# A change to a kernel

A Trainium2 kernel in raw Bass. Each change is traced through the code before it is run; then its result is given, and at the end why.

## The kernel

This version passes the check below.

~~~python
from contextlib import ExitStack
import concourse.bass as bass
from concourse import mybir
from concourse.alu_op_type import AluOpType as ALU
F32 = mybir.dt.float32
F32R = mybir.dt.float32r
I32 = mybir.dt.int32
ACT = mybir.ActivationFunctionType
P = 128
QUAD = 32
RING = 3
WARM_UP = 16
EXTRA_TURNS = 2
ACT_TILES = 1
class Plan:
    EARLY = 8
    LATE = ((2, 0), (2, 1))
    ROWS = 1000
    def __init__(self, table_rows, tiles):
        small = [f for f, rows in enumerate(table_rows) if rows == self.ROWS]
        self.by_product = small[:self.EARLY + len(self.LATE)]
        self.first = [0] * self.EARLY + [first for first, _ in self.LATE]
        assert len(self.by_product) == len(self.first)
        assert [p for _, p in self.LATE] == sorted(p for _, p in self.LATE)
        always = [f for f in range(len(table_rows)) if f not in self.by_product]
        n_by_first = sorted(range(len(self.first)), key=lambda n: -self.first[n])
        tables = always + [self.by_product[n] for n in n_by_first]
        self.slots = [0] + [1 + f for f in tables]
        self.slot = [1 + tables.index(f) for f in self.by_product]
        self.gathered = [tables[:len(always) + sum(first > t for first in self.first)] for t in range(tiles)]
        self.n = len(self.slots)
        self.steps = (self.n - 1) // 2
        assert self.n % 2 == 1
        self.per_block = next(f for f in range(self.n, 0, -1) if self.n % f == 0 and f * self.steps <= P)
        self.blocks = self.n // self.per_block
    def pair_row(self, f, g):
        a, b = sorted((self.slots[f], self.slots[g]))
        return P + a * self.n - a * (a + 1) // 2 + (b - a - 1)
def build_tower(nc, plan, dense_t, gather_ids, product_ids, tables, w_pairs, W_top1, W_top2,
                b1_cols, b2_cols, w3_cols, out):
    D, B = dense_t.shape
    N1, N2 = W_top2.shape
    NT = B // P
    NE, NP = plan.EARLY, len(plan.by_product)
    NG = [len(tables_of_tile) for tables_of_tile in plan.gathered]
    row_at = [sum(NG[:t]) for t in range(NT + 1)]
    NV = plan.n
    K, FB, NBLK = plan.steps, plan.per_block, plan.blocks
    PB = FB * K
    KR = next(k for k in range(P, 0, -1) if plan.ROWS % k == 0)
    KT = plan.ROWS // KR
    KV = KT - ACT_TILES
    PER_BANK = 512 // P
    cuts = [list(range(0, n, PER_BANK)) + [n] for n in NG]
    if cuts[-1][-1] - cuts[-1][-2] > 1:
        cuts[-1].insert(-1, NG[-1] - 1)
    NB = [len(c) - 1 for c in cuts]
    C1, C2 = N1 // P, N2 // P
    HALF = QUAD // 2
    assert ACT_TILES >= 1 and D == P and NV <= QUAD and KT * KR == plan.ROWS and HALF * NV <= 512 and C1 == 4
    assert plan.per_block - 1 + K < NV
    assert NT % 2 == 0 and NT >= 4
    turns = [[("turn", t, k) for k in range(NB[t])] for t in range(NT)]
    early = []
    ahead = [item for tile in turns for item in tile][:NB[0] + EXTRA_TURNS]
    for n in range(NE):
        early.append(("lookup", n))
        if n >= 1 and ahead:
            early.append(ahead.pop(0))
    early += ahead
    late = [[NE + x for x, (_, phase) in enumerate(plan.LATE) if phase == t] for t in range(NT)]
    def steps(t):
        left = [item for item in turns[t + 1] if item not in early] if t + 1 < NT else []
        made = [("lookup", n) for n in late[t]]
        before, until = (3, 4) if t == 0 else (1, 3)
        return left[:before], [("pairs", t, 0), ("pairs", t, 1)] + left[before:until], made + left[until:]
    order = list(early)
    for t in range(NT):
        for part in steps(t):
            order += part
    banks = [m % 4 if m < len(early) else m % 2 for m in range(len(order))]
    emptied = [max([x for x in range(m) if banks[x] == banks[m]], default=-1) + 1 for m in range(len(order))]
    def looked_up(n):
        return order.index(("lookup", n)) + 1
    def vectors(t):
        needed = [("turn", t, NB[t] - 1)] + [("lookup", n) for n in range(NP) if plan.first[n] <= t]
        return max(order.index(item) for item in needed) + 1
    def paired(t, part):
        return order.index(("pairs", t, part)) + 1
    parts = [range(0, 1), range(1, NBLK)]
    with ExitStack() as ctx:
        def sb(name, shape, dt=F32):
            return ctx.enter_context(nc.sbuf_tensor(name, shape, dt))
        def ps(name, shape):
            return ctx.enter_context(nc.psum_tensor(name, shape, F32))
        def sem(name):
            return ctx.enter_context(nc.semaphore(name))
        ids_g = sb("ids_g", [P, row_at[NT]], I32)
        ids_p = sb("ids_p", [KR, RING, B], I32)
        raw = sb("raw", [KR, RING, KT * D])
        high = sb("high", [KR, RING, KT * D], F32R)
        low = sb("low", [KR, RING, KT * D], F32R)
        onehot = sb("onehot", [KR, 2 * KT, B], F32R)
        row_int = sb("row_int", [P, KT], I32)
        row_no = sb("row_no", [P, KT])
        minus_row_no = sb("minus_row_no", [P, KT])
        distance = sb("distance", [KR, B])
        ident = sb("ident", [P, P])
        rows = sb("rows", [P, row_at[NT], D])
        dense = sb("dense", [D, B])
        vecs = sb("vecs", [D, B, NV])
        grid = sb("grid", [P, 2, NV + K, QUAD])
        packed = sb("packed", [P, 2, NBLK * PB])
        pairs = sb("pairs", [PB, 2, NBLK, P])
        wp = sb("wp", [PB, NBLK, N1])
        wd_ab = sb("wd_ab", [D, 2, N1])
        w2 = sb("w2", [P, C1, N2])
        w3 = sb("w3", [P, C2])
        b1 = sb("b1", [P, C1])
        b2 = sb("b2", [P, C2])
        h1 = sb("h1", [P, 2, C1, P])
        h2 = sb("h2", [P, 2, C2, P])
        y = sb("y", [1, B])
        turned = [ps(f"turned{k}", [P, 512]) for k in range(2)]
        gram = [ps(f"gram{k}", [P, 2, 512]) for k in range(2)]
        topA = ps("topA", [P, 512])
        topB = ps("topB", [P, 512])
        bank = [(turned + [topA, topB])[k] for k in banks]
        ids_g_in = sem("ids_g_in")
        table_in = [sem(f"table_in{n}") for n in range(NP)]
        dense_in = sem("dense_in")
        wp_in = sem("wp_in")
        wd_in = sem("wd_in")
        small_in = sem("small_in")
        rows_in = [[sem(f"rows_in{t}_{k}") for k in range(NB[t])] for t in range(NT)]
        out_done = sem("out_done")
        ident_zeroed = sem("ident_zeroed")
        gram_zeroed = sem("gram_zeroed")
        ident_ready = sem("ident_ready")
        iota_done = sem("iota_done")
        row_no_ready = sem("row_no_ready")
        high_ready = sem("high_ready")
        low_ready = sem("low_ready")
        onehot_dve = sem("onehot_dve")
        onehot_act = sem("onehot_act")
        distance_ready = sem("distance_ready")
        hot_used = sem("hot_used")
        bank_full = sem("bank_full")
        bank_copied = sem("bank_copied")
        dense_ready = sem("dense_ready")
        gram_ready = sem("gram_ready")
        grid_turned = sem("grid_turned")
        grid_ready = sem("grid_ready")
        packed_ready = sem("packed_ready")
        l1a = sem("l1a")
        l1b = sem("l1b")
        h1a_ready = sem("h1a_ready")
        h1b_ready = sem("h1b_ready")
        l2_done = sem("l2_done")
        h2_ready = sem("h2_ready")
        l3_done = sem("l3_done")
        y_ready = sem("y_ready")
        block = ctx.enter_context(nc.Block())
        @block.sync
        def _(sp):
            def table(n):
                if n >= RING:
                    sp.wait_ge(low_ready, n - RING + 1)
                    sp.wait_ge(onehot_dve, (n - RING + 1) * KV)
                    sp.wait_ge(onehot_act, (n - RING + 1) * ACT_TILES)
                sp.dma_start(raw[:, n % RING, :], tables[plan.by_product[n]].rearrange(
                    "(p k) d -> p (k d)", k=KT)).then_inc(table_in[n], 16)
                sp.dma_start(ids_p[:, n % RING, :], product_ids[n:n + 1, :].to_broadcast([KR, B])).then_inc(table_in[n], 16)
            def load_weights():
                sp.dma_start(wp[:, :, :], w_pairs).then_inc(wp_in, 16)
                sp.dma_start(w2[:, :, :], W_top2.rearrange("(c p) n -> p c n", p=P)).then_inc(small_in, 16)
                sp.dma_start(w3[:, :], w3_cols).then_inc(small_in, 16)
                sp.dma_start(b1[:, :], b1_cols).then_inc(small_in, 16)
                sp.dma_start(b2[:, :], b2_cols).then_inc(small_in, 16)
            sp.dma_start(ids_g[:, :], gather_ids).then_inc(ids_g_in, 16)
            for n in range(NE):
                table(n)
            sp.dma_start(dense[:, :], dense_t).then_inc(dense_in, 16)
            sp.dma_start(wd_ab[:, 0, :], W_top1[0:D, :]).then_inc(wd_in, 16)
            sp.dma_start(wd_ab[:, 1, :], W_top1[W_top1.shape[0] - D:, :]).then_inc(wd_in, 16)
            load_weights()
            for n in range(NE, NP):
                table(n)
            sp.wait_ge(y_ready, NT - 1)
            sp.dma_start(out, y[:, :]).then_inc(out_done, 16)
            sp.wait_ge(out_done, 16)
        @block.gpsimd
        def _(pool):
            pool.iota(row_int[:, :], pattern=[[1, KT]], base=0, channel_multiplier=KT).then_inc(iota_done, 1)
            pool.memset(ident[:, :], 0.0).then_inc(ident_zeroed, 1)
            pool.wait_ge(ident_zeroed, 1)
            pool.affine_select(out=ident[:, :], in_=ident[:, :], compare_op=ALU.not_equal, fill=1.0, base=0,
                               pattern=[[-1, P]], channel_multiplier=1).then_inc(ident_ready, 1)
            pool.wait_ge(ids_g_in, 16)
            for t in range(NT):
                for k in range(NB[t]):
                    for s in range(cuts[t][k], cuts[t][k + 1]):
                        at = row_at[t] + s
                        pool.indirect_dma_start(
                            rows[:, at, :], None, tables[plan.gathered[t][s]],
                            bass.IndirectOffsetOnAxis(ap=ids_g[:, at:at + 1], axis=0),
                        ).then_inc(rows_in[t][k], 16)
        @block.scalar
        def _(act):
            def split_high(n):
                act.wait_ge(table_in[n], 32)
                if n >= RING:
                    act.wait_ge(bank_full, looked_up(n - RING))
                act.activation(high[:, n % RING, :], raw[:, n % RING, :], ACT.Copy).then_inc(high_ready, 1)
            def compare(n):
                first = P * plan.first[n]
                if n >= 2:
                    act.wait_ge(bank_full, looked_up(n - 2))
                for x in range(ACT_TILES):
                    made = n * ACT_TILES + x
                    k = KV + x
                    if made:
                        act.wait_ge(onehot_act, made)
                    act.activation(distance[:, first:B], ids_p[:, n % RING, first:B], ACT.Abs,
                                   bias=minus_row_no[0:KR, k:k + 1]).then_inc(distance_ready, 1)
                    act.wait_ge(distance_ready, made + 1)
                    act.activation(onehot[:, (n % 2) * KT + k, first:B], distance[:, first:B], ACT.Relu,
                                   bias=1.0, scale=-1.0).then_inc(onehot_act, 1)
            copied = [0]
            def copy_bank(item):
                m = copied[0]
                copied[0] += 1
                act.wait_ge(bank_full, m + 1)
                if item[0] == "lookup":
                    first = P * plan.first[item[1]]
                    dst, src = vecs[:, first:B, plan.slot[item[1]]], bank[m][:, first:B]
                elif item[0] == "pairs":
                    _, t, part = item
                    ks = parts[part]
                    if t >= 2 and part == 0:
                        act.wait_ge(l1b, t - 1)
                    dst = pairs[:, t % 2, ks.start:ks.stop, :]
                    src = bank[m][0:PB, 0:len(ks) * P].rearrange("p (k b) -> p k b", b=P)
                else:
                    _, t, k = item
                    s, n = cuts[t][k], cuts[t][k + 1] - cuts[t][k]
                    dst = vecs[:, t * P:(t + 1) * P, 1 + s:1 + s + n].rearrange("d b s -> d s b")
                    src = bank[m][:, 0:n * P].rearrange("d (s b) -> d s b", s=n)
                act.activation(dst, src, ACT.Copy).then_inc(bank_copied, 1)
            def relu1(t):
                if t == 0:
                    act.wait_ge(small_in, 64)
                act.wait_ge(l1a, t + 1)
                if t >= 2:
                    act.wait_ge(l2_done, t - 1)
                for c in (0, 1):
                    act.activation(h1[:, t % 2, c, :], topA[:, c * P:(c + 1) * P], ACT.Relu,
                                   bias=b1[:, c:c + 1]).then_inc(h1a_ready, 1)
            def relu2(t):
                act.wait_ge(l2_done, t + 1)
                if t >= 2:
                    act.wait_ge(l3_done, t - 1)
                for c in range(C2):
                    act.activation(h2[:, t % 2, c, :], topA[:, 256 + c * P:256 + (c + 1) * P], ACT.Relu,
                                   bias=b2[:, c:c + 1]).then_inc(h2_ready, 1)
            split_high(0)
            act.wait_ge(row_no_ready, 2)
            compare(0)
            split_high(1)
            compare(1)
            for item in early:
                copy_bank(item)
                if item[0] == "lookup" and item[1] + 2 < NE:
                    split_high(item[1] + 2)
                    compare(item[1] + 2)
            for n in late[0]:
                split_high(n)
                compare(n)
            for t in range(NT):
                before_pairs, before_layer1, after = steps(t)
                if t >= 1:
                    relu2(t - 1)
                for item in before_pairs + before_layer1:
                    copy_bank(item)
                relu1(t)
                for n in late[t + 1] if t + 1 < NT else []:
                    split_high(n)
                    compare(n)
                for item in after:
                    copy_bank(item)
            relu2(NT - 1)
        @block.vector
        def _(dve):
            for k in range(2):
                dve.memset(gram[k][:, :, :], 0.0).then_inc(gram_zeroed, 1)
            dve.wait_ge(iota_done, 1)
            dve.tensor_copy(row_no[:, :], row_int[:, :]).then_inc(row_no_ready, 1)
            dve.wait_ge(row_no_ready, 1)
            dve.tensor_scalar(minus_row_no[:, :], row_no[:, :], -1.0, None, ALU.mult).then_inc(row_no_ready, 1)
            def compare(n, k):
                if n >= 2:
                    dve.wait_ge(hot_used, (n - 2) * KV + k + 1)
                first = P * plan.first[n]
                dve.tensor_scalar(onehot[:, (n % 2) * KT + k, first:B], ids_p[:, n % RING, first:B], row_no[0:KR, k:k + 1], None,
                                  ALU.is_equal).then_inc(onehot_dve, 1)
            def prepare(n):
                dve.wait_ge(table_in[n], 32)
                compare(n, 0)
                dve.wait_ge(high_ready, n + 1)
                if n >= RING:
                    dve.wait_ge(bank_full, looked_up(n - RING))
                dve.tensor_tensor(low[:, n % RING, :], raw[:, n % RING, :], high[:, n % RING, :].bitcast(F32),
                                  ALU.subtract).then_inc(low_ready, 1)
                for k in range(1, KV):
                    compare(n, k)
            for n in range(NE):
                prepare(n)
            dve.wait_ge(dense_in, 16)
            dve.tensor_copy(vecs[:, :, 0], dense[:, :]).then_inc(dense_ready, 1)
            dve.wait_ge(wd_in, 32)
            dve.tensor_tensor(wd_ab[:, 0, :], wd_ab[:, 0, :], wd_ab[:, 1, :], ALU.add).then_inc(dense_ready, 1)
            def make_grid(t):
                dve.wait_ge(gram_ready, t + 1)
                if t >= 2:
                    dve.wait_ge(bank_full, paired(t - 2, 1))
                src = gram[t % 2][:, :, 0:HALF * NV].rearrange("f k (c g) -> f g k c", g=NV)
                dve.transpose(grid[:, t % 2, 0:NV, :].rearrange("b g (k c) -> b g k c", k=2), src)\
                   .then_inc(grid_turned, 1)
                dve.wait_ge(grid_turned, t + 1)
                pack(t, 0)
                dve.tensor_copy(grid[:, t % 2, NV:NV + K, NV - K:NV],
                                grid[:, t % 2, 0:K, NV - K:NV]).then_inc(grid_ready, 1)
                dve.wait_ge(grid_ready, t + 1)
                pack(t, 1)
            def pack(t, part):
                first, n = FB * parts[part].start, FB * len(parts[part])
                one = grid[:, t % 2, first + 1, first:first + 1]
                diagonals = bass.AP(tensor=one.tensor, offset=one.offset,
                                    ap=[list(one.ap[0]), [QUAD + 1, n], [QUAD, K]])
                dve.tensor_copy(packed[:, t % 2, first * K:(first + n) * K].rearrange("b (f k) -> b f k", k=K),
                                diagonals).then_inc(packed_ready, 1)
            def relu1(t):
                if t == 0:
                    dve.wait_ge(small_in, 64)
                dve.wait_ge(l1b, t + 1)
                if t >= 2:
                    dve.wait_ge(l2_done, t - 1)
                for c in (2, 3):
                    dve.tensor_scalar(h1[:, t % 2, c, :], topB[:, (c - 2) * P:(c - 1) * P], b1[:, c:c + 1], 0.0,
                                      ALU.add, ALU.max).then_inc(h1b_ready, 1)
            def copy_y(t, n):
                dve.wait_ge(l3_done, t + n)
                at = 256 + P * (t % 2)
                dve.tensor_copy(y[0:1, t * P:(t + n) * P], topB[0:1, at:at + n * P]).then_inc(y_ready, 1)
            for n in late[0]:
                prepare(n)
            for t in range(NT):
                if t >= 2:
                    copy_y(t - 2, 1)
                make_grid(t)
                relu1(t)
                for n in late[t + 1] if t + 1 < NT else []:
                    prepare(n)
            copy_y(NT - 2, 2)
        @block.tensor
        def _(pe):
            filled = [0]
            def fill_bank(item):
                m = filled[0]
                filled[0] += 1
                if emptied[m]:
                    pe.wait_ge(bank_copied, emptied[m])
                dst = bank[m]
                if item[0] == "lookup":
                    n = item[1]
                    cols = slice(P * plan.first[n], B)
                    for k in range(KT):
                        if k < KV:
                            pe.wait_ge(onehot_dve, n * KV + k + 1)
                        else:
                            pe.wait_ge(onehot_act, n * ACT_TILES + k - KV + 1)
                        if k == 0:
                            pe.wait_ge(high_ready, n + 1)
                        hot = onehot[:, (n % 2) * KT + k, cols]
                        pe.matmul(dst[:, cols], high[:, n % RING, k * D:(k + 1) * D], hot, start=(k == 0), stop=False)
                        if k == 0:
                            pe.wait_ge(low_ready, n + 1)
                        last = pe.matmul(dst[:, cols], low[:, n % RING, k * D:(k + 1) * D], hot, start=False,
                                         stop=(k == KT - 1))
                        if k < KV:
                            last.then_inc(hot_used, 1)
                elif item[0] == "pairs":
                    _, t, part = item
                    pe.wait_ge(packed_ready, 2 * t + part + 1)
                    for x, k in enumerate(parts[part]):
                        last = pe.transpose(dst[0:PB, x * P:(x + 1) * P], packed[:, t % 2, k * PB:(k + 1) * PB],
                                            ident[:, :])
                else:
                    _, t, k = item
                    s, n = cuts[t][k], cuts[t][k + 1] - cuts[t][k]
                    pe.wait_ge(rows_in[t][k], 16 * n)
                    for x in range(n):
                        last = pe.transpose(dst[:, x * P:(x + 1) * P], rows[:, row_at[t] + s + x, :], ident[:, :])
                last.then_inc(bank_full, 1)
            def make_gram(t):
                pe.wait_ge(bank_copied, vectors(t))
                if t == 0:
                    pe.wait_ge(dense_ready, 1)
                    pe.wait_ge(gram_zeroed, 2)
                if t >= 2:
                    pe.wait_ge(grid_turned, t - 1)
                for c in range(QUAD):
                    if c == HALF and t >= 2:
                        pe.wait_ge(h1b_ready, 2 * t)
                        layer3(t - 2)
                    for i in range(4):
                        b = t * P + QUAD * i + c
                        col = (c % HALF) * NV
                        last = pe.matmul(gram[t % 2][QUAD * i:QUAD * i + NV, c // HALF, col:col + NV],
                                         vecs[:, b, 0:NV], vecs[:, b, 0:NV], start=True, stop=True)
                last.then_inc(gram_ready, 1)
            def chunk(c):
                return (topA, topB)[c // 2][:, (c % 2) * P:(c % 2 + 1) * P]
            def layer1_dense(t):
                if t == 0:
                    pe.wait_ge(bank_copied, len(early))
                    pe.wait_ge(dense_ready, 2)
                else:
                    pe.wait_ge(h2_ready, C2 * t)
                    if t >= 2:
                        pe.wait_ge(y_ready, t - 1)
                for c in range(C1):
                    pe.matmul(chunk(c), wd_ab[:, 0, c * P:(c + 1) * P], dense[:, t * P:(t + 1) * P],
                              start=(c % 2 == 0), stop=False, skip_group_check=True)
            def layer1_pairs(t):
                if t == 0:
                    pe.wait_ge(wp_in, 16)
                pe.wait_ge(bank_copied, paired(t, 0))
                for c in range(C1):
                    pe.matmul(chunk(c), wp[:, 0, c * P:(c + 1) * P], pairs[:, t % 2, 0, :], start=False,
                              stop=False, skip_group_check=True)
                pe.wait_ge(bank_copied, paired(t, 1))
                for c in range(C1):
                    for k in parts[1]:
                        last = pe.matmul(chunk(c), wp[:, k, c * P:(c + 1) * P], pairs[:, t % 2, k, :], start=False,
                                         stop=(k == NBLK - 1), skip_group_check=True)
                    if c == 1:
                        last.then_inc(l1a, 1)
                last.then_inc(l1b, 1)
            def layer2(t):
                pe.wait_ge(h1a_ready, 2 * (t + 1))
                for c in range(C1):
                    if c == 2:
                        pe.wait_ge(h1b_ready, 2 * (t + 1))
                    for c2 in range(C2):
                        last = pe.matmul(topA[:, 256 + c2 * P:256 + (c2 + 1) * P], w2[:, c, c2 * P:(c2 + 1) * P],
                                         h1[:, t % 2, c, :], start=(c == 0 and c2 == 0), stop=(c == C1 - 1),
                                         skip_group_check=True)
                last.then_inc(l2_done, 1)
            def layer3(t):
                pe.wait_ge(h2_ready, C2 * (t + 1))
                for c in range(C2):
                    last = pe.matmul(topB[0:1, 256 + P * (t % 2):256 + P * (t % 2 + 1)], w3[:, c:c + 1], h2[:, t % 2, c, :], start=(c == 0),
                                     stop=(c == C2 - 1))
                last.then_inc(l3_done, 1)
            pe.wait_ge(ident_ready, 1)
            for _ in range(WARM_UP):
                pe.matmul(topB[:, 0:P], ident[:, :], ident[:, :], start=True, stop=True)
            for item in early:
                fill_bank(item)
            for t in range(NT):
                make_gram(t)
                if t == 0:
                    pe.wait_ge(small_in, 64)
                before_pairs, before_layer1, after = steps(t)
                if t == 0:
                    layer1_dense(t)
                else:
                    layer2(t - 1)
                for item in before_pairs:
                    fill_bank(item)
                for item in before_layer1:
                    fill_bank(item)
                    if t > 0 and item == ("pairs", t, 0):
                        layer1_dense(t)
                layer1_pairs(t)
                for item in after:
                    fill_bank(item)
            layer2(NT - 1)
            layer3(NT - 2)
            layer3(NT - 1)
def kernel(**inputs):
    import numpy as np
    import concourse.bacc as bacc
    from concourse.bass_utils import run_bass_kernel_spmd
    dense = np.asarray(inputs["r_dense_features"])
    ids = np.asarray(inputs["ids"])
    B, F = ids.shape
    tables = [np.ascontiguousarray(inputs[f"tbl_{f}"]) for f in range(F)]
    plan = Plan([t.shape[0] for t in tables], B // P)
    W_top1 = np.ascontiguousarray(inputs["W_top1"])
    C1, C2 = inputs["b_top1"].shape[0] // P, inputs["b_top2"].shape[0] // P
    order = [[plan.pair_row(f, (f + k) % plan.n) for f in range(plan.per_block * blk, plan.per_block * (blk + 1))
              for k in range(1, plan.steps + 1)] for blk in range(plan.blocks)]
    w_pairs = np.ascontiguousarray(np.stack([W_top1[rows] for rows in order], axis=1))
    by_tile = ids.reshape(B // P, P, F)
    arrays = {
        "dense_t": np.ascontiguousarray(dense.T),
        "gather_ids": np.concatenate([by_tile[t][:, plan.gathered[t]] for t in range(B // P)], axis=1),
        "product_ids": np.ascontiguousarray(ids.T[plan.by_product]),
        "w_pairs": w_pairs,
        "W_top1": W_top1,
        "W_top2": np.ascontiguousarray(inputs["W_top2"]),
        "b1_cols": np.ascontiguousarray(np.asarray(inputs["b_top1"]).reshape(C1, P).T),
        "b2_cols": np.ascontiguousarray(np.asarray(inputs["b_top2"]).reshape(C2, P).T),
        "w3_cols": np.ascontiguousarray(np.asarray(inputs["W_top3"]).reshape(C2, P).T),
    }
    arrays |= {f"tbl_{f}": t for f, t in enumerate(tables)}
    nc = bacc.Bacc("TRN2", target_bir_lowering=False, num_devices=1)
    ap = {n: nc.dram_tensor(n, a.shape, mybir.dt.from_np(a.dtype), kind="ExternalInput").ap()
          for n, a in arrays.items()}
    y = nc.dram_tensor("y_out", (B, 1), F32, kind="ExternalOutput").ap()
    build_tower(nc, plan, ap["dense_t"], ap["gather_ids"], ap["product_ids"],
                [ap[f"tbl_{f}"] for f in range(F)], ap["w_pairs"], ap["W_top1"], ap["W_top2"],
                ap["b1_cols"], ap["b2_cols"], ap["w3_cols"], y.rearrange("b o -> o b"))
    r = run_bass_kernel_spmd(nc, [arrays], core_ids=[0])
    return r.results[0]["y_out"]
~~~

## The check

Each version is built for the chip and then run in the instruction-level simulator with its race detector on. The run must end, and the outputs must be finite and agree with the reference within bounds. A version can fail by a data race, a semaphore race, a deadlock, NaN or inf, wrong values, a read of memory that it has not written, or a refusal by the build. The simulator fills memory that was never written with NaN and refuses most reads of bytes that still belong to an earlier tile.

## Change 1, to the kernel above

~~~diff
--- before.py
+++ after.py
@@ -10,6 +10,7 @@
 QUAD = 32
 RING = 3
 WARM_UP = 16
+TURNS = ((2, 2, 2), (0, 1, 1))
 EXTRA_TURNS = 2
 ACT_TILES = 1
 class Plan:
@@ -51,11 +52,13 @@
     KT = plan.ROWS // KR
     KV = KT - ACT_TILES
     PER_BANK = 512 // P
+    BANKS = 3
     cuts = [list(range(0, n, PER_BANK)) + [n] for n in NG]
     if cuts[-1][-1] - cuts[-1][-2] > 1:
         cuts[-1].insert(-1, NG[-1] - 1)
     NB = [len(c) - 1 for c in cuts]
     C1, C2 = N1 // P, N2 // P
+    Y0 = C2 * P
     HALF = QUAD // 2
     assert ACT_TILES >= 1 and D == P and NV <= QUAD and KT * KR == plan.ROWS and HALF * NV <= 512 and C1 == 4
     assert plan.per_block - 1 + K < NV
@@ -72,13 +75,13 @@
     def steps(t):
         left = [item for item in turns[t + 1] if item not in early] if t + 1 < NT else []
         made = [("lookup", n) for n in late[t]]
-        before, until = (3, 4) if t == 0 else (1, 3)
-        return left[:before], [("pairs", t, 0), ("pairs", t, 1)] + left[before:until], made + left[until:]
+        a, b, c = TURNS[min(t, 1)]
+        return left[:a], [("pairs", t, 0)] + left[a:b] + [("pairs", t, 1)] + left[b:c], made + left[c:]
     order = list(early)
     for t in range(NT):
         for part in steps(t):
             order += part
-    banks = [m % 4 if m < len(early) else m % 2 for m in range(len(order))]
+    banks = [m % (BANKS + 3) if m < len(early) else m % BANKS for m in range(len(order))]
     emptied = [max([x for x in range(m) if banks[x] == banks[m]], default=-1) + 1 for m in range(len(order))]
     def looked_up(n):
         return order.index(("lookup", n)) + 1
@@ -121,11 +124,12 @@
         h1 = sb("h1", [P, 2, C1, P])
         h2 = sb("h2", [P, 2, C2, P])
         y = sb("y", [1, B])
-        turned = [ps(f"turned{k}", [P, 512]) for k in range(2)]
-        gram = [ps(f"gram{k}", [P, 2, 512]) for k in range(2)]
+        turned = [ps(f"turned{k}", [P, 512]) for k in range(BANKS)]
+        gram = ps("gram", [P, 2, 512])
         topA = ps("topA", [P, 512])
         topB = ps("topB", [P, 512])
-        bank = [(turned + [topA, topB])[k] for k in banks]
+        topC = ps("topC", [P, 512])
+        bank = [(turned + [topA, topB, topC])[k] for k in banks]
         ids_g_in = sem("ids_g_in")
         table_in = [sem(f"table_in{n}") for n in range(NP)]
         dense_in = sem("dense_in")
@@ -261,7 +265,7 @@
                 if t >= 2:
                     act.wait_ge(l3_done, t - 1)
                 for c in range(C2):
-                    act.activation(h2[:, t % 2, c, :], topA[:, 256 + c * P:256 + (c + 1) * P], ACT.Relu,
+                    act.activation(h2[:, t % 2, c, :], topC[:, c * P:(c + 1) * P], ACT.Relu,
                                    bias=b2[:, c:c + 1]).then_inc(h2_ready, 1)
             split_high(0)
             act.wait_ge(row_no_ready, 2)
@@ -278,10 +282,10 @@
                 compare(n)
             for t in range(NT):
                 before_pairs, before_layer1, after = steps(t)
+                for item in before_pairs + before_layer1:
+                    copy_bank(item)
                 if t >= 1:
                     relu2(t - 1)
-                for item in before_pairs + before_layer1:
-                    copy_bank(item)
                 relu1(t)
                 for n in late[t + 1] if t + 1 < NT else []:
                     split_high(n)
@@ -291,8 +295,7 @@
             relu2(NT - 1)
         @block.vector
         def _(dve):
-            for k in range(2):
-                dve.memset(gram[k][:, :, :], 0.0).then_inc(gram_zeroed, 1)
+            dve.memset(gram[:, :, :], 0.0).then_inc(gram_zeroed, 1)
             dve.wait_ge(iota_done, 1)
             dve.tensor_copy(row_no[:, :], row_int[:, :]).then_inc(row_no_ready, 1)
             dve.wait_ge(row_no_ready, 1)
@@ -323,7 +326,7 @@
                 dve.wait_ge(gram_ready, t + 1)
                 if t >= 2:
                     dve.wait_ge(bank_full, paired(t - 2, 1))
-                src = gram[t % 2][:, :, 0:HALF * NV].rearrange("f k (c g) -> f g k c", g=NV)
+                src = gram[:, :, 0:HALF * NV].rearrange("f k (c g) -> f g k c", g=NV)
                 dve.transpose(grid[:, t % 2, 0:NV, :].rearrange("b g (k c) -> b g k c", k=2), src)\
                    .then_inc(grid_turned, 1)
                 dve.wait_ge(grid_turned, t + 1)
@@ -350,8 +353,8 @@
                                       ALU.add, ALU.max).then_inc(h1b_ready, 1)
             def copy_y(t, n):
                 dve.wait_ge(l3_done, t + n)
-                at = 256 + P * (t % 2)
-                dve.tensor_copy(y[0:1, t * P:(t + n) * P], topB[0:1, at:at + n * P]).then_inc(y_ready, 1)
+                at = Y0 + P * (t % 2)
+                dve.tensor_copy(y[0:1, t * P:(t + n) * P], topC[0:1, at:at + n * P]).then_inc(y_ready, 1)
             for n in late[0]:
                 prepare(n)
             for t in range(NT):
@@ -406,17 +409,16 @@
                 pe.wait_ge(bank_copied, vectors(t))
                 if t == 0:
                     pe.wait_ge(dense_ready, 1)
-                    pe.wait_ge(gram_zeroed, 2)
-                if t >= 2:
-                    pe.wait_ge(grid_turned, t - 1)
+                    pe.wait_ge(gram_zeroed, 1)
+                else:
+                    pe.wait_ge(grid_turned, t)
                 for c in range(QUAD):
                     if c == HALF and t >= 2:
-                        pe.wait_ge(h1b_ready, 2 * t)
                         layer3(t - 2)
                     for i in range(4):
                         b = t * P + QUAD * i + c
                         col = (c % HALF) * NV
-                        last = pe.matmul(gram[t % 2][QUAD * i:QUAD * i + NV, c // HALF, col:col + NV],
+                        last = pe.matmul(gram[QUAD * i:QUAD * i + NV, c // HALF, col:col + NV],
                                          vecs[:, b, 0:NV], vecs[:, b, 0:NV], start=True, stop=True)
                 last.then_inc(gram_ready, 1)
             def chunk(c):
@@ -426,9 +428,8 @@
                     pe.wait_ge(bank_copied, len(early))
                     pe.wait_ge(dense_ready, 2)
                 else:
-                    pe.wait_ge(h2_ready, C2 * t)
-                    if t >= 2:
-                        pe.wait_ge(y_ready, t - 1)
+                    pe.wait_ge(h1a_ready, 2 * t)
+                    pe.wait_ge(h1b_ready, 2 * t)
                 for c in range(C1):
                     pe.matmul(chunk(c), wd_ab[:, 0, c * P:(c + 1) * P], dense[:, t * P:(t + 1) * P],
                               start=(c % 2 == 0), stop=False, skip_group_check=True)
@@ -448,19 +449,23 @@
                         last.then_inc(l1a, 1)
                 last.then_inc(l1b, 1)
             def layer2(t):
+                if t >= 1:
+                    pe.wait_ge(h2_ready, C2 * t)
+                    if min(t, NT - 2) >= 1:
+                        pe.wait_ge(y_ready, min(t, NT - 2))
                 pe.wait_ge(h1a_ready, 2 * (t + 1))
                 for c in range(C1):
                     if c == 2:
                         pe.wait_ge(h1b_ready, 2 * (t + 1))
                     for c2 in range(C2):
-                        last = pe.matmul(topA[:, 256 + c2 * P:256 + (c2 + 1) * P], w2[:, c, c2 * P:(c2 + 1) * P],
+                        last = pe.matmul(topC[:, c2 * P:(c2 + 1) * P], w2[:, c, c2 * P:(c2 + 1) * P],
                                          h1[:, t % 2, c, :], start=(c == 0 and c2 == 0), stop=(c == C1 - 1),
                                          skip_group_check=True)
                 last.then_inc(l2_done, 1)
             def layer3(t):
                 pe.wait_ge(h2_ready, C2 * (t + 1))
                 for c in range(C2):
-                    last = pe.matmul(topB[0:1, 256 + P * (t % 2):256 + P * (t % 2 + 1)], w3[:, c:c + 1], h2[:, t % 2, c, :], start=(c == 0),
+                    last = pe.matmul(topC[0:1, Y0 + P * (t % 2):Y0 + P * (t % 2 + 1)], w3[:, c:c + 1], h2[:, t % 2, c, :], start=(c == 0),
                                      stop=(c == C2 - 1))
                 last.then_inc(l3_done, 1)
             pe.wait_ge(ident_ready, 1)
@@ -474,18 +479,16 @@
                     pe.wait_ge(small_in, 64)
                 before_pairs, before_layer1, after = steps(t)
                 if t == 0:
-                    layer1_dense(t)
+                    layer1_dense(0)
                 else:
                     layer2(t - 1)
-                for item in before_pairs:
+                for item in before_pairs + before_layer1:
                     fill_bank(item)
-                for item in before_layer1:
-                    fill_bank(item)
-                    if t > 0 and item == ("pairs", t, 0):
-                        layer1_dense(t)
                 layer1_pairs(t)
                 for item in after:
                     fill_bank(item)
+                if t + 1 < NT:
+                    layer1_dense(t + 1)
             layer2(NT - 1)
             layer3(NT - 2)
             layer3(NT - 1)
~~~

### Trace

**1. Hunks in order.**
- `TURNS` and `BANKS = 3` are new; `Y0 = C2 * P`.
- `steps(t)` splits turns by `a, b, c`.
- `banks` becomes `m % 6` early and `m % 3` later.
- PSUM is now three `turned`, one two-bank `gram`, and `topA`, `topB`, `topC`.
- `relu2` reads `topC` cols 0:256. ACT copies banks before `relu2(t-1)`.
- One memset and one `gram_zeroed` increment replace two. `make_grid` reads the single `gram`, and `copy_y` reads `topC` from `Y0`.
- `make_gram` waits `grid_turned >= t`; the `h1b_ready` wait before `layer3` is gone.
- `layer1_dense` waits `h1a_ready` and `h1b_ready` instead of `h2_ready` and `y_ready`, and moves to the end of the previous loop trip.
- `layer2` gains `h2_ready` and `y_ready` waits and writes `topC`. `layer3` writes `topC[0:1, Y0...]`.

**2. Sizes.** The input shapes are not printed. The layout fits B=512, NT=4, NV=27, K=13, FB=9, NBLK=3, PB=117, C1=4, C2=2, KT=8, KV=7. PSUM is 3+2+3 = 8 banks, exactly the eight available. `Y0`=256, so `layer3` uses 256:384 or 384:512, inside one bank. Pairs part 1 uses 2*128 columns.

**3. Order list.** With 16 always-gathered tables, NG=[18,18,16,16] and NB=[5,5,4,5]. `early` has 8 lookups and 7 turns, so 15 items. Then come 15:T12, 16:T13, 17:P00, 18:P01, 19:L8, 20:T14, 21:P10, 22:T20, 23:P11, 24:L9, 25-27:T21-T23, 28:P20, 29:T30, 30:P21, 31-34:T31-T34, 35:P30, 36:P31. Both engines walk the parts in this sequence, so `filled` and `copied` agree.

**4. Bank reuse.** Items 0..14 use 0..5,0..5,0,1,2. Item 15 uses bank 0, whose last user is 12, so it waits `bank_copied >= 13`. Item 21 uses bank 0, last user 18, and waits 19. Item 36 uses bank 0, last user 33, and waits 34. `topC` (bank 5) holds items 5 and 11; `layer1_dense(0)` waits `bank_copied >= 15` before any top bank is reused. `layer2(0)` follows it on PE, which covers `topC` too.

**5. Single gram.** Can `make_gram(t)` overwrite data still being transposed? At t=1 it waits `grid_turned >= 1`, at t=3 it waits 3; increment t belongs to the transpose of tile t-1. The memset covers both banks, so partitions 27..31 of each quadrant stay zero, and its one increment matches the wait of 1. DVE's `make_grid(t-1)` needs only `gram_ready` t and, from tile 2, an older `bank_full`, so no cycle forms.

**6. Early dense product.** `layer1_dense(1)` is issued at the end of trip 0. It overwrites `topA` and `topB` after `h1a_ready >= 2` and `h1b_ready >= 2`, both from `relu1(0)`. For t=3 the values are 6 and 6, from `relu1(2)`. The group stays open over `make_gram` and `layer2`; do those clear its bits? They write `gram` and `topC`, and the fills write `turned`, so `topA` and `topB` keep their bits. Chunks 0 and 2 start; 1 and 3 find clear bits and overwrite.

**7. ACT order.** Trip 1 runs P10, T20, P11 copies, `relu2(0)`, `relu1(1)`, L9 and T21-T23. Could a copy wait on something behind `relu2(0)`? PE fills 21..23 need `packed_ready` 3 and 4 and old copies. `pack(1)` needs `gram_ready` 2. None needs `h2_ready`. `make_gram(2)` needs `bank_copied >= 28`, reached after `relu1(1)`, and `layer3(0)` there needs `h2_ready >= 2`, already produced. For trip 2 the copy of P20 needs `l1b >= 1`. No deadlock appears.

**8. New layer2 waits.** `layer2(1)` waits `h2_ready >= 2`, `y_ready >= 1`. `copy_y(0,1)` needs `l3_done >= 1` from `layer3(0)` in `make_gram(2)`, which precedes it. `layer2(2)` waits 4 and 2; `copy_y(1,1)` needs `layer3(1)` in `make_gram(3)`, also earlier. `layer2(3)` waits 6 and `min(3,2)` = 2. All can be met. Final `y_ready` is 3, as SP expects.

**9. topC in the middle trips.** `topC` now has PE writes from `layer2` and `layer3`, ACT reads in `relu2`, and DVE reads in `copy_y`. At t=2, `layer3(0)` waits `h2_ready >= 2`, after `relu2(0)` has finished. `layer2(1)` then waits for `copy_y(0)`. At t=3, `layer3(1)` waits `h2_ready >= 4`, so `relu2(1)` is done. Both trips keep the bank free. The accumulation bits are safe too: each `layer2` and each `layer3` is contiguous on PE, and a start clears bits, not data.

**10. topC in the tail.** PE ends with `layer2(NT - 1)`, `layer3(NT - 2)`, `layer3(NT - 1)`. `layer2(3)` raises `l2_done` to 4. ACT then runs `relu2(3)`: `act.wait_ge(l2_done, t + 1)` is 4, its `l3_done >= 2` is already met by `layer3(1)`, and it reads `topC[:, 0:128]` and `[:, 128:256]`.
Meanwhile PE goes to `layer3(2)`. Its only wait is `h2_ready >= 2*3 = 6`, which `layer2(3)` itself already required. It writes `topC[0:1, 256:384]`.
Does anything order this write against the `relu2(3)` reads? `h2_ready >= 8` is awaited only by `layer3(3)`. `relu2(3)` awaits no `l3_done` above 2. Nothing orders them either way.

**11. Is it a fault with disjoint columns?** The Trainium skill's PSUM page states that two different engines on the same bank and 32-partition quadrant collide even at disjoint columns, and that guarding must be by bank × quadrant. The write touches partition 0 of the bank that ACT reads in all partitions, so quadrant 0 is shared. Before the change these were `topB` and `topA`, separate banks. The old `h1b_ready` wait before `layer3` and the joint `copy_y(NT - 2, 2)` guarded precisely such bank sharing.

**12. Remaining tail.** `layer3(3)` waits `h2_ready >= 8`, so it follows `relu2(3)`, and `copy_y(2,2)` waits `l3_done >= 4`, so it is alone. Values stay correct if the collision has no effect, since the columns are disjoint.

**13. Weighing.** Waits, slots, shapes and accumulation close everywhere else. The one open place is `layer3(NT - 2)` writing `topC` while `relu2(NT - 1)` reads it. No semaphore separates them, so a detector that works by bank is expected to report it. Only a detector that compares bytes, or a timing in which the two never overlap, would let the version through. The forecast is a data race through a PSUM bank conflict.

Verdict before the run: it fails with a data race (chance of passing: 20 in 100).

### Result

The version failed with a data race.

~~~text
PsumBankConflict: PSUM bank conflict (core 0): Activation READ(topC) and the earlier PE WRITE(topC) both use PSUM bank 7, partitions 0-31, and nothing orders them: the earlier instruction is PE instruction #870 and engine Activation is only synchronized with PE instructions through #868.
Prior Instruction I-1799 :  PE Matmult out=[dt.float32@topC_set+256:[[512, 1], [1, 128]]] in=[dt.float32@h2_set+128:[[512, 128], [1, 128]], dt.float32@w3_set+1:[[2, 128], [1, 1]]] start_tensor_calc=False stop_tensor_calc=True tile_size=(128, 32) tile_position=(0, 0)  update:S[l3_done]++1
Current Instruction I-498 : ACT Activation wait:S[l3_done]>=2 out=[dt.float32@h2_set+256:[[512, 128], [1, 128]]] in=[dt.float32@topC_set:[[512, 128], [1, 128]], dt.float32@b2_set:[[2, 128], [1, 1]], 1, 0] func=ActivationFunctionType.Relu  update:S[h2_ready]++1
~~~

## Trying a fix

Step 10 found it, with step 11's bank rule: PE #870 is the second matmul of `layer3(2)`, writing `topC+256`, while ACT I-498 is `relu2(3)` reading `topC`. ACT is synchronized only through #868. The tail's `layer3(NT - 2)` needs a wait for all `h2_ready` increments.

~~~diff
--- before.py
+++ after.py
@@ -491,4 +491,5 @@
                     layer1_dense(t + 1)
             layer2(NT - 1)
+            pe.wait_ge(h2_ready, C2 * NT)
             layer3(NT - 2)
             layer3(NT - 1)
~~~

With NT=4 and C2=2 the wait is for 8, which both activations of `relu2(3)` complete, so PE enters `topC` only after those reads. `relu2(3)` needs `l2_done >= 4` and `l3_done >= 2`, both raised before the new wait, so no cycle forms. In the middle trips `h2_ready` and `y_ready` already keep `topC` apart. The remaining risk is a fault that the report hid; it looks small because this conflict lies in the tail. Chance of passing: 93 in 100.

The patched version passed the check.

The run confirms that the tail wait closes the conflict and that nothing in the check stood behind it; the patched version was not run on a chip. The patch cures the fault: PE waits for both activations of `relu2(NT - 1)`. It gives up running `layer3(NT - 2)` beside `relu2(NT - 1)`, and keeps all of change 1. A wait for `l3_done` 3 in `relu2(NT - 1)` would order the two the other way.

## Why change 1 failed

The PSUM page of the Trainium skill gives the deciding rule: accesses of two engines must be ordered per bank and quadrant, not per address. Before the change, separate banks protected these lines: `relu2` read `topA` while `layer3` wrote `topB`. On a chip, overlap of the two accesses raises `PSUM_COLLISION` and can give the read wrong data; not run.

The trace in hindsight. Steps 10 and 11 decided it: `h2_ready` 6 and `l3_done` 2 are both met early, and disjoint columns do not excuse a shared bank. Step 13 errs in "a timing in which the two never overlap, would let the version through": the message objects that "nothing orders them", which is a missing order and not an overlap in time. Step 2 inferred B=512 and NT=4 from unprinted shapes; the message's `h2_set` row of 512 agrees with C2=2, and its `l3_done>=2` with tile 3. The result settles the doubt whether the checker works by bank or by bytes.

To carry over. When outputs of two PSUM stages are moved into one bank, recheck the drained tail of the loop as well as its middle trips: accesses of any two different engines to one bank and quadrant must be ordered, two reads included, even at disjoint columns.
